# A change to a kernel

A Trainium2 kernel in raw Bass. Each change is traced through the code before it is run; then its result is given, and at the end why.

## The inputs

From the reference program:

~~~python
kernel_name = 'mk_prb_d1_jaxref_r8_0d6f52'
_drawn_inputs = setup_inputs
def setup_inputs(seed: int=0):
    np.random.seed(seed)
    _w = jnp.asarray
    def _L0_attn_setup():
        import jax, jax.numpy as jnp
        import numpy as np
        DIM_IN, DIM_K, DIM_V, N_QUERY = (128, 128, 128, 8)
        def _kaiming_uniform(key, shape):
            fan_in = shape[-2] if len(shape) > 1 else shape[-1]
            gain = 1.0 / np.sqrt(3.0)
            bound = gain * np.sqrt(3.0 / fan_in)
            return jax.random.uniform(key, shape, jnp.float32, -bound, bound)
        key = jax.random.key(seed)
        kx, kq, kk, kv, ko = jax.random.split(key, 5)
        x = jax.random.normal(kx, (4, 256, DIM_IN), dtype=jnp.float32)
        proj_q = _kaiming_uniform(kq, (N_QUERY, DIM_IN, DIM_K))
        proj_k = _kaiming_uniform(kk, (DIM_IN, DIM_K))
        proj_v = _kaiming_uniform(kv, (DIM_IN, DIM_V))
        proj_o = _kaiming_uniform(ko, (N_QUERY, DIM_IN, DIM_V))
        return {'x': x, 'proj_q': proj_q, 'proj_k': proj_k, 'proj_v': proj_v, 'proj_o': proj_o}
    _L0_attn_in = _L0_attn_setup()
    def _L0_ffn_setup():
        import jax, jax.numpy as jnp
        import numpy as np
        A, M, H = (4, 128, 128)
        E, N = (8, 512)
        key = jax.random.key(seed)
        kx, k1, k2 = jax.random.split(key, 3)
        x = jax.random.normal(kx, (A, M, H), dtype=jnp.float32)
        w1 = jax.random.normal(k1, (E, H, N), dtype=jnp.float32) * 0.02
        w2 = jax.random.normal(k2, (E, N, H), dtype=jnp.float32) * 0.02
        return {'x': x, 'w1': w1, 'w2': w2}
    _L0_ffn_in = _L0_ffn_setup()
    _d = {'L0_attn_x': _L0_attn_in['x'], 'L0_attn_proj_q': _L0_attn_in['proj_q'], 'L0_attn_proj_k': _L0_attn_in['proj_k'], 'L0_attn_proj_v': _L0_attn_in['proj_v'], 'L0_attn_proj_o': _L0_attn_in['proj_o'], 'L0_ffn_w1': _L0_ffn_in['w1'], 'L0_ffn_w2': _L0_ffn_in['w2']}
    _x0 = _d['L0_attn_x']
    _d['L0_attn_x'] = jax.random.normal(jax.random.fold_in(jax.random.key(seed), 1), (8, 1024, 128), dtype=_x0.dtype)
    del _x0
    return _d
def setup_inputs(seed=0):
    import zlib
    import numpy as np
    out = dict(_drawn_inputs(seed))
    spreads = {}
    factors = {}
    for name, (base, spread) in spreads.items():
        noise = np.random.default_rng([zlib.crc32(name.encode()), seed]).standard_normal(out[name].shape)
        drawn = base * np.exp(spread * noise) if base else spread * noise
        out[name] = jnp.asarray(drawn.astype(out[name].dtype))
    for name, factor in factors.items():
        out[name] = (out[name] * factor).astype(out[name].dtype)
    return out
~~~

## The kernel

This version passes the check below. Parts that the changes do not touch are left out, as marked.

~~~python
import math
import concourse.bass as bass
from concourse import mybir
from contextlib import ExitStack
F32, F16, U32 = mybir.dt.float32, mybir.dt.float16, mybir.dt.uint32
ALU = mybir.AluOpType
ACT = mybir.ActivationFunctionType
AX_X = mybir.AxisListType.X
P = 128
EPS = 1e-5
TINY = 2.0 ** -100
EXPONENT = 0x7F800000
LOG_BOOST = math.log(16.0)
def attention_ffn(nc, x, wq, wk, wv, wo, w1, w2, out):
    B, N, D = x.shape
    H = wq.shape[0]
    E, _, M = w1.shape
    assert D == P and N % 1024 == 0 and H == 8
    NT = N // P
    TILES = B * NT
    PAIRS = B * H
    UNITS = 2 * PAIRS
    HALF = N // 2
    HT = NT // 2
    STEPS = NT // 2
    MC = M // P
    YW = P + 2
    RING = 4
    AHEAD = NT + 1
    LN_END = TILES - AHEAD
    SEGMENTS = [
# ... lines 32 to 38 left out
    FFN_AT = 1
    x_tiles = x.rearrange("b (t p) d -> p (b t) d", p=P)
    out_tiles = out.rearrange("b (t p) d -> p (b t) d", p=P)
    ctx = ExitStack()
    with ctx:
        def sb(name, shape, dt):
            return ctx.enter_context(nc.sbuf_tensor(name, shape, dt))
        def pb(name, shape, dt=F32):
            return ctx.enter_context(nc.psum_tensor(name, shape, dt))
        def sem(name):
            return ctx.enter_context(nc.semaphore(name))
        xacc = sb("xacc", [P, TILES, D], F32)
        xn_hi = sb("xn_hi", [P, TILES, D], F16)
        xn_lo = sb("xn_lo", [P, TILES, D], F16)
        xT = sb("xT", [P, 2, TILES * P], F16)
        xn32 = sb("xn32", [P, D], F32)
        stats = sb("stats", [P, 6], F32)
        mean_var = sb("mean_var", [P, AHEAD + 1, 2], F32)
        var_eps = sb("var_eps", [P, AHEAD + 1], F32)
        rstd = sb("rstd", [P, AHEAD + 1], F32)
# ... lines 59 to 73 left out
        centre = sb("centre", [P, P], F32)
        g_hi = sb("g_hi", [P, RING * HALF], F16)
# ... lines 76 to 81 left out
        t_hi = sb("t_hi", [P, HALF], F16)
        t_lo = sb("t_lo", [P, HALF], F16)
# ... lines 84 to 87 left out
        wq_sb = pr32[:, 0, :].rearrange("p (h k) -> p h k", h=H)
        wo_sb = pr32[:, 1, :].rearrange("p (h k) -> p h k", h=H)
        wqT = pr32[:, 2, :].rearrange("p (h k) -> p h k", h=H)
        woT = pr32[:, 3, :]
        wkv = sb("wkv", [P, 2, P], F32)
        wkvT = sb("wkvT", [P, 2 * P], F32)
        w1T = sb("w1T", [P, 2, M], F32)
        boost = sb("boost", [P, 1], F32)
        scores = [pb(f"scores{n}", [P, 2 * HALF]) for n in range(2)]
        max_ps = pb("max_ps", [P, 2 * HALF])
        t_ps = pb("t_ps", [P, HALF])
        misc = pb("misc", [P, 512])
        misc16 = misc[:, :].bitcast(F16)
        max16 = max_ps[:, :].bitcast(F16)
        w_in, kv_in, x_in, x_in2 = sem("w_in"), sem("kv_in"), sem("x_in"), sem("x_in2")
        w1_in = [sem("w1_in0"), sem("w1_in1")]
        consts, slot_set = sem("consts"), sem("slot_set")
        transposed, evacuated, folded = sem("transposed"), sem("evacuated"), sem("folded")
        amax_ready, amax_spread, scales_a, scales, hi_ready, weights_ready = (
            sem(n) for n in ("amax_ready", "amax_spread", "scales_a", "scales", "hi_ready", "weights_ready"))
        ln_stats, ln_mean, ln_var, ln_rstd, ln_xn32, ln_hi, xn_ready = (
            sem(n) for n in ("ln_stats", "ln_mean", "ln_var", "ln_rstd", "ln_xn32", "ln_hi", "xn_ready"))
        xT_ps, xT_ready = sem("xT_ps"), sem("xT_ready")
        g_ps, g_hi_ready, g_lo_ready = sem("g_ps"), sem("g_hi_ready"), sem("g_lo_ready")
        max_scores, max_done = sem("max_scores"), sem("max_done")
        max_turned, max_negated, max_landed = sem("max_turned"), sem("max_negated"), sem("max_landed")
        scores_ready, exp_done, p_hi_ready, p_lo_ready = (
            sem(n) for n in ("scores_ready", "exp_done", "p_hi_ready", "p_lo_ready"))
        pv_done, t_hi_ready, t_lo_ready = sem("pv_done"), sem("t_hi_ready"), sem("t_lo_ready")
        y_ps, y_recip, y_recip_c, y_added = sem("y_ps"), sem("y_recip"), sem("y_recip_c"), sem("y_added")
# ... lines 118 to 121 left out
        block = ctx.enter_context(nc.Block())
        def x_hi(tile, count=1):
            return xT[:, 0, bass.ds(tile * P, count * P)]
        def x_lo(tile, count=1):
            return xT[:, 1, bass.ds(tile * P, count * P)]
        def g_slot(tensor, pair, half, at=0, width=HALF):
            return tensor[:, bass.ds((pair % 2) * (2 * HALF) + (half * HALF + at), width)]
        @block.sync
        def _(sp):
            sp.dma_start(xacc[:, 0:NT, :], x_tiles[:, 0:NT, :]).then_inc(x_in, 16)
            sp.dma_start(wkv[:, 0, :], wk).then_inc(kv_in, 16)
            sp.dma_start(wkv[:, 1, :], wv).then_inc(kv_in, 16)
            sp.dma_start(wo_sb, wo.rearrange("h d v -> d h v")).then_inc(w_in, 16)
            sp.dma_start(xacc[:, NT:TILES, :], x_tiles[:, NT:TILES, :]).then_inc(x_in2, 16)
            def load_expert(e):
                sp.dma_start(w1_e[:, e % 2, :], w1[e]).then_inc(w1_in[e % 2], 16)
                sp.dma_start(w2_e[:, e % 2, :, :], w2[e].rearrange("(c p) d -> p c d", p=P))\
                  .then_inc(w1_in[e % 2], 16)
            for e in range(2):
                load_expert(e)
            def ring_at(pair, half):
                return (pair % 2) * (2 * HALF) + half * HALF
# ... lines 144 to 151 left out
            def pair(p, ln, finish, g0, g1, maxima):
                odd_at, even_at = early(ring_at(p, 1)), early(ring_at(p + 1, 0))
                odd_negated, even_negated = early(2 * p + 2), early(2 * p + 3)
                if finish:
                    tile, done = early(p - H), early(p - (H - 1))
                    sp.wait_ge(tile_done, done)
                    sp.dma_start(out_tiles[:, bass.ds(tile, 1), :], xacc[:, bass.ds(tile, 1), :])\
                      .then_inc(stored, 16)
                put_max(odd_at, 1, odd_negated)
                if maxima:
                    put_max(even_at, 0, even_negated)
# ... lines 163 to 180 left out
        def _(pool):
            pool.memset(ident[:, :], 0.0).then_inc(consts, 1)
            pool.memset(minus_half[:, :], -0.5).then_inc(consts, 1)
            pool.wait_ge(consts, 1)
            pool.affine_select(out=ident[:, :], in_=ident[:, :], compare_op=ALU.not_equal, fill=1.0,
                               base=0, pattern=[[-1, P]], channel_multiplier=1).then_inc(consts, 1)
            pool.wait_ge(consts, 3)
            pool.tensor_copy(centre[:, :], ident[:, :]).then_inc(consts, 1)
            pool.tensor_copy(ident16[:, :], ident[:, :]).then_inc(consts, 1)
            pool.wait_ge(consts, 5)
            pool.memset(centre[0:1, :], -1.0).then_inc(consts, 1)
            pool.wait_ge(consts, 6)
            pool.memset(centre[0:1, 0:1], 0.0).then_inc(consts, 1)
            pool.wait_ge(ln_var, 1)
            pool.tensor_tensor(rstd[:, 0:AHEAD], var_eps[:, 0:AHEAD], minus_half[:, :], ALU.pow)\
                .then_inc(ln_rstd, AHEAD)
            pool.wait_ge(amax_ready, 2)
            pool.partition_all_reduce(amax_all[:, 0:2], amax[:, 0:2], P, bass.bass_isa.ReduceOp.max)\
                .then_inc(amax_spread, 1)
            def pair(p, ln, finish, g0, g1, maxima):
                for half in range(2):
                    for s in range(STEPS):
                        i = 2 * STEPS * p + STEPS * half + s
                        if ln and half == 0 and s == 3:
                            pool.wait_ge(ln_var, p + 2)
                            pool.tensor_tensor(rstd[:, AHEAD:AHEAD + 1], var_eps[:, AHEAD:AHEAD + 1],
                                               minus_half[:, 0:1], ALU.pow).then_inc(ln_rstd, 1)
                        pool.wait_ge(p_hi_ready, i + 1)
                        if not isinstance(i, int) or i >= RING:
                            pool.wait_ge(pv_done, i - (RING - 1))
                        pool.tensor_tensor(pr_lo[:, s % RING, :], pr32[:, s % RING, :],
                                           pr_hi[:, s % RING, :], ALU.subtract).then_inc(p_lo_ready, 1)
            for n, (first, last, *does) in enumerate(SEGMENTS):
                if last - first == 1:
                    pair(first, *does)
                else:
                    with pool.Fori(first, last) as p:
                        pair(p, *does)
                if n == FFN_AT:
                    pool.wait_ge(amax_ready, 3)
                    pool.partition_all_reduce(amax_all[:, 2:3], amax[:, 2:3], P,
                                              bass.bass_isa.ReduceOp.max).then_inc(amax_spread, 1)
        @block.scalar
        def _(act):
            act.dma_start(wq_sb, wq.rearrange("h d k -> d h k")).then_inc(w_in, 16)
            act.wait_ge(transposed, 1)
            act.activation(wqT, scores[0][:, :].rearrange("p (h k) -> p h k", h=H), ACT.Copy)\
               .then_inc(evacuated, 1)
            act.wait_ge(transposed, 3)
            act.activation(woT, scores[1][:, :], ACT.Copy).then_inc(evacuated, 1)
            act.wait_ge(scales, 1)
            act.activation(a_hi[:, :, :], scores[0][:, :].rearrange("p (h k) -> p h k", h=H), ACT.Copy,
                           scale=inv_scale[:, 0:1]).then_inc(hi_ready, 1)
            act.activation(c_hi[:, :, 0:P], scores[1][:, :].rearrange("p (h k) -> p h k", h=H), ACT.Copy,
                           scale=inv_scale[:, 1:2]).then_inc(hi_ready, 1)
            def g_high(source, pair, half, unit):
                act.wait_ge(g_ps, unit + 1)
                act.activation(g_slot(g_hi, pair, half), source, ACT.Copy).then_inc(g_hi_ready, 1)
            for u, source in enumerate((scores[0][:, 0:HALF], scores[0][:, HALF:2 * HALF], scores[1][:, 0:HALF])):
                g_high(source, u // 2, u % 2, u)
            def t_high(unit):
                act.wait_ge(pv_done, STEPS * (unit + 1))
                if not isinstance(unit, int) or unit > 0:
                    act.wait_ge(y_ps, 2 * unit)
                act.activation(t_hi[:, :], t_ps[:, :], ACT.Copy).then_inc(t_hi_ready, 1)
            def pair(p, ln, finish, g0, g1, maxima):
                start = isinstance(p, int) and p == 0
                for half in range(2):
                    u = 2 * p + half
                    for s in range(STEPS):
                        i = 2 * STEPS * p + STEPS * half + s
                        act.wait_ge(scores_ready, i + 1)
                        if not (start and half == 0):
                            act.wait_ge(p_lo_ready, i - (RING - 1))
                        act.activation(pr32[:, s % RING, :], scores[s % 2][:, :], ACT.Exp,
                                       bias=boost[:, 0:1], scale=scale[:, 0:1]).then_inc(exp_done, 1)
                        if s == 0 and (g0, g1)[half]:
                            g_high(misc[:, :], p + 1 + half, 1 - half, u + 3)
                        if s == 1 and not (start and half == 0):
                            t_high(u - 1)
                        act.wait_ge(exp_done, i + 1)
                        if not (start and half == 0):
                            act.wait_ge(pv_done, i - (RING - 1))
                        act.activation(pr_hi[:, s % RING, :], pr32[:, s % RING, :], ACT.Copy)\
                           .then_inc(p_hi_ready, 1)
            for n, (first, last, *does) in enumerate(SEGMENTS):
                if last - first == 1:
                    pair(first, *does)
                else:
                    with act.Fori(first, last) as p:
                        pair(p, *does)
                if n == FFN_AT:
                    for e in range(E):
                        act.wait_ge(w1_turned, e + 1)
                        if e >= 2:
                            act.wait_ge(f_ps, e - 1)
                        act.activation(w1T[:, e % 2, :], max_ps[:, (e % 2) * 512:(e % 2) * 512 + M], ACT.Copy)\
                           .then_inc(w1_evacuated, 1)
            t_high(UNITS - 1)
        @block.tensor
        def _(pe):
            def three_pass(dst, lhs_hi, lhs_lo, rhs_hi, rhs_lo, start=True, stop=True):
                pe.matmul(dst, lhs_hi, rhs_hi, start=start, stop=False)
                pe.matmul(dst, lhs_hi, rhs_lo, start=False, stop=False)
                return pe.matmul(dst, lhs_lo, rhs_hi, start=False, stop=stop)
            pe.wait_ge(consts, 7)
            pe.wait_ge(w_in, 32)
            pe.wait_ge(kv_in, 32)
            for h in range(H):
                last = pe.matmul(scores[0][:, h * P:(h + 1) * P], wq_sb[:, h, :], centre[:, :], start=True, stop=True)
            last.then_inc(transposed, 1)
            for n in range(2):
                last = pe.matmul(t_ps[:, n * P:(n + 1) * P], wkv[:, n, :], centre[:, :], start=True, stop=True)
            last.then_inc(transposed, 1)
            for h in range(H):
                last = pe.matmul(scores[1][:, h * P:(h + 1) * P], wo_sb[:, h, :], ident[:, :], start=True, stop=True)
            last.then_inc(transposed, 1)
            for t in range(AHEAD):
                pe.wait_ge(xn_ready, t + 1)
                dst = (max16[:, t * 2 * P:(t + 1) * 2 * P] if t < NT else misc16[:, 0:2 * P])
                pe.transpose(dst[:, 0:P], xn_hi[:, t, :], ident16[:, :])
                last = pe.transpose(dst[:, P:2 * P], xn_lo[:, t, :], ident16[:, :])
                if t in (HT - 1, NT - 1, AHEAD - 1):
                    last.then_inc(xT_ps, 1)
            pe.wait_ge(evacuated, 3)
            for h in range(H):
                last = pe.matmul(scores[0][:, h * P:(h + 1) * P], wqT[:, h, :], wkvT[:, 0:P], start=True, stop=True)
            last.then_inc(folded, 1)
            for n in range(2):
                last = pe.matmul(scores[1][:, n * 512:(n + 1) * 512], wkvT[:, P:2 * P],
                                 woT[:, n * 512:(n + 1) * 512], start=True, stop=True)
            last.then_inc(folded, 1)
            def batch_tile(pair):
                return (pair // H) * NT
            def project(dst, pair, half):
                tile = batch_tile(pair) + half * HT
                h = pair % H
                a_h, a_l = a_hi[:, bass.ds(h, 1), :], a_lo[:, bass.ds(h, 1), :]
                three_pass(dst, a_h, a_l, x_hi(tile, HT), x_lo(tile, HT)).then_inc(g_ps, 1)
            def max_tile(dst, pair, half, t):
                queries = g_slot(g_hi, pair, half, t * P, P)
                for n in range(2):
                    last = pe.matmul(dst[:, n * HALF:(n + 1) * HALF], queries,
                                     x_hi(batch_tile(pair) + n * HT, HT), start=True, stop=True)
                last.then_inc(max_scores, 1)
            def turn_max(unit, slot):
                pe.wait_ge(max_done, HT * (unit + 1))
                pe.transpose(misc16[0:HT, 0:P], row_max[:, slot, :], ident16[:, :]).then_inc(max_turned, 1)
            pe.wait_ge(weights_ready, 2)
            pe.wait_ge(xT_ready, AHEAD)
            for u, dst in enumerate((scores[0][:, 0:HALF], scores[0][:, HALF:2 * HALF], scores[1][:, 0:HALF])):
                project(dst, u // 2, u % 2)
            for j in range(2 * HT):
                if j == 0:
                    pe.wait_ge(g_lo_ready, 3)
                if j >= 3:
                    pe.wait_ge(max_done, j - 2)
                max_tile((max_ps, scores[0], scores[1])[j % 3], 0, j // HT, j % HT)
            turn_max(0, 0)
            def weigh(k_pair, k_step, ring):
                tile = batch_tile(k_pair) + 2 * k_step
                for j in range(2):
                    first, last = k_step == 0 and j == 0, k_step == STEPS - 1 and j == 1
                    keys_hi, keys_lo = xn_hi[:, bass.ds(tile + j, 1), :], xn_lo[:, bass.ds(tile + j, 1), :]
                    p_hi, p_lo = pr_hi[:, ring, j * HALF:(j + 1) * HALF], pr_lo[:, ring, j * HALF:(j + 1) * HALF]
                    done = three_pass(t_ps[:, :], keys_hi, keys_lo, p_hi, p_lo, start=first, stop=last)
                done.then_inc(pv_done, 1)
            def head_out(pair, g):
                c_h, c_l = c_hi[:, bass.ds(pair % H, 1), :], c_lo[:, bass.ds(pair % H, 1), :]
                for q in range(2):
                    cols = slice((2 * g + q) * P, (2 * g + q + 1) * P)
                    last = three_pass(misc[:, q * 256:q * 256 + YW], t_hi[:, cols], t_lo[:, cols], c_h, c_l)
                last.then_inc(y_ps, 1)
            def ffn(dst, tile):
                return three_pass(dst, x_hi(tile), x_lo(tile), f_hi[:, :], f_lo[:, :])
            def pair(p, ln, finish, g0, g1, maxima):
                start = isinstance(p, int) and p == 0
                for half in range(2):
# ... lines 359 to 362 left out
                    for s in range(STEPS):
# ... lines 364 to 370 left out
                            last = three_pass(scores[s % 2][:, j * HALF:(j + 1) * HALF], x_hi(tile), x_lo(tile),
                                              g_slot(g_hi, p, half), g_slot(g_lo, p, half))
                        last.then_inc(scores_ready, 1)
                        if s == 0 and has_g:
                            if begun and not (start and half == 1):
                                pe.wait_ge(y_added, 2 * u - 2)
                            else:
                                pe.wait_ge(max_negated, 1)
                            pe.wait_ge(xT_ready, p + AHEAD if ln else TILES)
                            project(misc[:, :], p + 1 + half, 1 - half)
                        if s == 1 and (half == 0 or maxima):
                            if half == 0 and finish:
                                pe.wait_ge(tile_done, p - (H - 1))
                            elif half == 1 and ln:
                                pe.wait_ge(xT_ready, p + AHEAD + 1)
                            elif has_g:
                                pe.wait_ge(g_lo_ready, u + 4)
                            turn_max(u + 1, 1 - half)
                        if s == 3 and begun:
                            pe.wait_ge(y_added, 2 * u - 1)
                            head_out(before, 1)
                        if maxima:
                            if s == 0:
                                pe.wait_ge(g_lo_ready, u + 3)
                            pe.wait_ge(max_done, HT * (u + 2) + s)
                            max_tile(max_ps, p + 1, half, s)
                        if begun or s >= 2:
                            pe.wait_ge(p_lo_ready, i - 1)
                            if s == 2 and begun:
                                pe.wait_ge(t_lo_ready, u)
                            if s < 2:
                                weigh(before, s + 2, (s + 2) % RING)
                            else:
                                weigh(p, s - 2, (s + 2) % RING)
                        if s == 0 and half == 0 and finish:
                            if has_g:
                                pe.wait_ge(g_lo_ready, u + 4)
                            else:
                                pe.wait_ge(y_added, 2 * u - 2)
                            pe.wait_ge(weights_ready, 3)
                            ffn(misc[:, 0:D], p - H).then_inc(ffn_ps, 1)
                        if s == 0 and half == 1 and ln:
                            pe.wait_ge(g_lo_ready, u + 4)
                            pe.wait_ge(xn_ready, p + AHEAD + 1)
                            pe.transpose(misc16[:, 0:P], xn_hi[:, bass.ds(p + AHEAD, 1), :], ident16[:, :])
                            pe.transpose(misc16[:, P:2 * P], xn_lo[:, bass.ds(p + AHEAD, 1), :], ident16[:, :])\
                              .then_inc(xT_ps, 1)
                        if s == 2 and begun:
                            if half == 0 or maxima:
                                pe.wait_ge(max_negated, u + 2)
                            head_out(before, 0)
            def fold_ffn():
                for e in range(E + 1):
                    if e < E:
                        pe.wait_ge(w1_in[e % 2], 32 * (e // 2 + 1))
                        if e == 0:
                            pe.wait_ge(max_done, HT * (2 * H + 2))
                        if e >= 2:
                            pe.wait_ge(w1_evacuated, e - 1)
# ... lines 430 to 465 left out
        def _(dve):
            dve.memset(xn_hi[:, :, 0:1], 1.0).then_inc(slot_set, 1)
            dve.memset(xn_lo[:, :, 0:1], 0.0).then_inc(slot_set, 1)
            dve.memset(boost[:, :], LOG_BOOST).then_inc(slot_set, 1)
            dve.memset(c_hi[:, :, P:YW], 0.0).then_inc(slot_set, 1)
            dve.memset(c_lo[:, :, P:YW], 0.0).then_inc(slot_set, 1)
            dve.wait_ge(slot_set, 5)
            dve.memset(c_hi[0:1, :, P:P + 1], 1.0).then_inc(slot_set, 1)
            def tile_stats(t, slot, count):
                dve.bn_stats(stats[:, :], xacc[:, bass.ds(t, 1), :]).then_inc(ln_stats, 1)
                if isinstance(t, int):
                    dve.wait_ge(ln_stats, count)
                    tile_mean(slot)
            def tile_mean(slot):
                dve.bn_aggr(mean_var[:, slot, :], stats[:, :]).then_inc(ln_mean, 1)
            def normalise(t, slot, count):
                dve.tensor_scalar(xn32[:, 1:D], xacc[:, bass.ds(t, 1), 1:D], mean_var[:, slot, 0:1],
                                  rstd[:, slot:slot + 1], ALU.subtract, ALU.mult).then_inc(ln_xn32, 1)
                dve.wait_ge(ln_xn32, count)
                dve.tensor_copy(xn_hi[:, bass.ds(t, 1), 1:D], xn32[:, 1:D]).then_inc(ln_hi, 1)
                dve.wait_ge(ln_hi, count)
                dve.tensor_tensor(xn_lo[:, bass.ds(t, 1), 1:D], xn32[:, 1:D], xn_hi[:, bass.ds(t, 1), 1:D],
                                  ALU.subtract).then_inc(xn_ready, 1)
            dve.wait_ge(x_in, 16)
            for t in range(AHEAD):
                if t == NT:
                    dve.wait_ge(x_in2, 16)
                if t > 0:
                    dve.wait_ge(ln_mean, t)
                tile_stats(t, t, t + 1)
            dve.wait_ge(ln_mean, AHEAD)
            dve.tensor_scalar_add(var_eps[:, 0:AHEAD], mean_var[:, 0:AHEAD, 1], EPS).then_inc(ln_var, 1)
            dve.wait_ge(transposed, 2)
            dve.tensor_copy(wkvT[:, :], t_ps[:, 0:2 * P]).then_inc(evacuated, 1)
            dve.wait_ge(ln_rstd, AHEAD)
            for t in range(AHEAD):
                if t > 0:
                    dve.wait_ge(xn_ready, t)
                normalise(t, t, t + 1)
            def power_of_two(n0, n1, done):
                dve.tensor_scalar_max(amax_floor[:, n0:n1], amax_all[:, n0:n1], TINY).then_inc(scales_a, 1)
                dve.wait_ge(scales_a, 2 * done + 1)
# ... lines 508 to 532 left out
            def g_low(source, pair, half, unit):
                dve.wait_ge(g_hi_ready, unit + 1)
                dve.tensor_tensor(g_slot(g_lo, pair, half), source, g_slot(g_hi, pair, half), ALU.subtract)\
                   .then_inc(g_lo_ready, 1)
            def take_max(source, unit, slot, t):
                dve.wait_ge(max_scores, HT * unit + t + 1)
                dve.reduce_max(row_max[:, slot, t:t + 1], source, AX_X).then_inc(max_done, 1)
            def negate_max(unit, slot):
                dve.wait_ge(max_turned, unit + 1)
                if not isinstance(unit, int) or unit >= 2:
                    dve.wait_ge(max_landed, 16 * (unit - 1))
                dve.tensor_scalar_mul(minus_max[:, slot, :], misc16[0:HT, 0:P], -1.0).then_inc(max_negated, 1)
            for u, source in enumerate((scores[0][:, 0:HALF], scores[0][:, HALF:2 * HALF], scores[1][:, 0:HALF])):
                g_low(source, u // 2, u % 2, u)
            for j in range(2 * HT):
                take_max((max_ps, scores[0], scores[1])[j % 3][:, :], j // HT, j // HT, j % HT)
            negate_max(0, 0)
            def add_head(first_tile, g, count):
                dve.wait_ge(y_ps, count + 1)
                if not isinstance(count, int) or count > 0:
                    dve.wait_ge(y_added, count)
                dve.reciprocal(recip[:, :], misc[:, :].rearrange("p (q c) -> p q c", c=256)[:, :, P]).then_inc(y_recip, 1)
                dve.wait_ge(y_recip, count + 1)
                dve.tensor_scalar(recip_c[:, :], recip[:, :], scale[:, 1:2], None, ALU.mult).then_inc(y_recip_c, 1)
                dve.wait_ge(y_recip_c, count + 1)
                for q in range(2):
                    acc = xacc[:, bass.ds(first_tile + (2 * g + q), 1), :]
                    last = dve.scalar_tensor_tensor(out=acc, in0=misc[:, q * 256:q * 256 + D], scalar=recip_c[:, q:q + 1],
                                                    in1=acc, op0=ALU.mult, op1=ALU.add)
                last.then_inc(y_added, 1)
            def pair(p, ln, finish, g0, g1, maxima):
                start = isinstance(p, int) and p == 0
                for half in range(2):
                    u = 2 * p + half
                    begun = not (start and half == 0)
                    before = ((p - 1 + half) // H) * NT + (1 - half) * HT
                    for s in range(STEPS):
                        if s == 1 and (half == 0 or maxima):
                            negate_max(u + 1, 1 - half)
                        if s == 3 and begun:
                            add_head(before, 1, 2 * u - 1)
                        if s == 2 and half == 0 and ln:
                            dve.wait_ge(ln_stats, p + AHEAD + 1)
                        if maxima:
                            take_max(max_ps[:, :], u + 2, half, s)
                        if s == 2 and half == 0 and ln and not start:
                            tile_mean(AHEAD)
                        if s == 0 and (g0, g1)[half]:
                            g_low(misc[:, :], p + 1 + half, 1 - half, u + 3)
                        if s == 0 and half == 0 and finish:
                            dve.wait_ge(ffn_ps, p - (H - 1))
                            dve.wait_ge(y_added, 2 * u - 2)
                            tile = xacc[:, bass.ds(p - H, 1), :]
                            dve.scalar_tensor_tensor(out=tile, in0=misc[:, 0:D], scalar=scale[:, 2:3], in1=tile,
                                                     op0=ALU.mult, op1=ALU.add).then_inc(tile_done, 1)
                        if s == 0 and half == 1 and ln:
                            dve.wait_ge(xT_ps, p + 4)
                            dve.tensor_copy(xT[:, :, bass.ds((p + AHEAD) * P, P)],
                                            misc16[:, 0:2 * P].rearrange("p (k c) -> p k c", k=2)).then_inc(xT_ready, 1)
                        if s == 1 and begun:
                            dve.wait_ge(t_hi_ready, u)
                            dve.tensor_tensor(t_lo[:, :], t_ps[:, :], t_hi[:, :], ALU.subtract).then_inc(t_lo_ready, 1)
                        if s == 1 and half == 0 and ln:
                            dve.wait_ge(ln_mean, p + AHEAD)
                            tile_stats(p + AHEAD, AHEAD, p + AHEAD + 1)
                        if s == 2 and half == 0 and ln:
                            dve.wait_ge(ln_mean, p + AHEAD + 1)
                            dve.tensor_scalar_add(var_eps[:, AHEAD:AHEAD + 1], mean_var[:, AHEAD, 1:2], EPS)\
                               .then_inc(ln_var, 1)
                        if s == 2 and begun:
                            add_head(before, 0, 2 * u - 2)
                        if s == 3 and half == 0 and ln:
                            dve.wait_ge(ln_rstd, p + AHEAD + 1)
                            dve.wait_ge(xn_ready, p + AHEAD)
                            normalise(p + AHEAD, AHEAD, p + AHEAD + 1)
            for n, (first, last_pair, *does) in enumerate(SEGMENTS):
                if last_pair - first == 1:
                    pair(first, *does)
# ... lines 611 to 635 left out
_INS = ['L0_attn_x', 'L0_attn_proj_q', 'L0_attn_proj_k', 'L0_attn_proj_v', 'L0_attn_proj_o', 'L0_ffn_w1', 'L0_ffn_w2']
def kernel(**inputs):
# ... lines 638 to 643 left out
    for name in _INS:
        a = _np.ascontiguousarray(inputs[name])
        arrays[f"in_{name}_dram"] = a
        args.append(nc.dram_tensor(f"in_{name}_dram", a.shape, _mybir.dt.from_np(a.dtype), kind="ExternalInput").ap())
    shape = inputs['L0_attn_x'].shape
    args.append(nc.dram_tensor("out_0_dram", shape, _mybir.dt.float32, kind="ExternalOutput").ap())
# ... lines 650 to 653 left out
~~~

## The check

Each version is built for the chip and then run in the instruction-level simulator with its race detector on. The run must end, and the outputs must be finite and agree with the reference within bounds. A version can fail by a data race, a semaphore race, a deadlock, NaN or inf, wrong values, a read of memory that it has not written, or a refusal by the build. The simulator fills memory that was never written with NaN and refuses most reads of bytes that still belong to an earlier tile. The race detector takes semaphore waits and drains, with what follows from them, as order. Queue order serves between TensorE's matmuls and transposes, except in the row-tile case below; on another engine it does not order a compute instruction's write after an earlier compute instruction's read, whatever the distance. It also counts as data races, when nothing orders them, two engines on one PSUM bank and 32-partition quadrant, reads included; two matmuls from different row tiles of one tiling mode into one bank and quadrant; and two Pool instructions in which different Q7 cores both read or both write the same 16 partitions, the cores being counted from each operand's start partition. A wait on an engine's compute instruction covers its earlier compute instructions. Most reads of SBUF or PSUM bytes last written under another tensor's name are refused, padding included.

## Change 1, to the kernel above

~~~diff
--- before.py
+++ after.py
@@ -51,8 +51,8 @@
         xn_hi = sb("xn_hi", [P, TILES, D], F16)
         xn_lo = sb("xn_lo", [P, TILES, D], F16)
         xT = sb("xT", [P, 2, TILES * P], F16)
-        xn32 = sb("xn32", [P, D], F32)
-        stats = sb("stats", [P, 6], F32)
+        xn32 = sb("xn32", [P, AHEAD, D], F32)
+        stats = sb("stats", [P, AHEAD + 1, 6], F32)
         mean_var = sb("mean_var", [P, AHEAD + 1, 2], F32)
         var_eps = sb("var_eps", [P, AHEAD + 1], F32)
         rstd = sb("rstd", [P, AHEAD + 1], F32)
@@ -99,10 +99,12 @@
         misc = pb("misc", [P, 512])
         misc16 = misc[:, :].bitcast(F16)
         max16 = max_ps[:, :].bitcast(F16)
-        w_in, kv_in, x_in, x_in2 = sem("w_in"), sem("kv_in"), sem("x_in"), sem("x_in2")
+        q_in, o_in, kv_in = sem("q_in"), sem("o_in"), sem("kv_in")
+        x_in, x_in2 = sem("x_in"), sem("x_in2")
         w1_in = [sem("w1_in0"), sem("w1_in1")]
         consts, slot_set = sem("consts"), sem("slot_set")
-        transposed, evacuated, folded = sem("transposed"), sem("evacuated"), sem("folded")
+        transposed, evacuated, kv_ready, folded = (
+            sem(n) for n in ("transposed", "evacuated", "kv_ready", "folded"))
         amax_ready, amax_spread, scales_a, scales, hi_ready, weights_ready = (
             sem(n) for n in ("amax_ready", "amax_spread", "scales_a", "scales", "hi_ready", "weights_ready"))
         ln_stats, ln_mean, ln_var, ln_rstd, ln_xn32, ln_hi, xn_ready = (
@@ -128,11 +130,10 @@
             return tensor[:, bass.ds((pair % 2) * (2 * HALF) + (half * HALF + at), width)]
         @block.sync
         def _(sp):
-            sp.dma_start(xacc[:, 0:NT, :], x_tiles[:, 0:NT, :]).then_inc(x_in, 16)
             sp.dma_start(wkv[:, 0, :], wk).then_inc(kv_in, 16)
             sp.dma_start(wkv[:, 1, :], wv).then_inc(kv_in, 16)
-            sp.dma_start(wo_sb, wo.rearrange("h d v -> d h v")).then_inc(w_in, 16)
-            sp.dma_start(xacc[:, NT:TILES, :], x_tiles[:, NT:TILES, :]).then_inc(x_in2, 16)
+            sp.dma_start(xacc[:, 0:AHEAD, :], x_tiles[:, 0:AHEAD, :]).then_inc(x_in, 16)
+            sp.dma_start(xacc[:, AHEAD:TILES, :], x_tiles[:, AHEAD:TILES, :]).then_inc(x_in2, 16)
             def load_expert(e):
                 sp.dma_start(w1_e[:, e % 2, :], w1[e]).then_inc(w1_in[e % 2], 16)
                 sp.dma_start(w2_e[:, e % 2, :, :], w2[e].rearrange("(c p) d -> p c d", p=P))\
@@ -222,8 +223,9 @@
                                               bass.bass_isa.ReduceOp.max).then_inc(amax_spread, 1)
         @block.scalar
         def _(act):
-            act.dma_start(wq_sb, wq.rearrange("h d k -> d h k")).then_inc(w_in, 16)
-            act.wait_ge(transposed, 1)
+            act.dma_start(wq_sb, wq.rearrange("h d k -> d h k")).then_inc(q_in, 16)
+            act.dma_start(wo_sb, wo.rearrange("h d v -> d h v")).then_inc(o_in, 16)
+            act.wait_ge(transposed, 2)
             act.activation(wqT, scores[0][:, :].rearrange("p (h k) -> p h k", h=H), ACT.Copy)\
                .then_inc(evacuated, 1)
             act.wait_ge(transposed, 3)
@@ -236,7 +238,7 @@
             def g_high(source, pair, half, unit):
                 act.wait_ge(g_ps, unit + 1)
                 act.activation(g_slot(g_hi, pair, half), source, ACT.Copy).then_inc(g_hi_ready, 1)
-            for u, source in enumerate((scores[0][:, 0:HALF], scores[0][:, HALF:2 * HALF], scores[1][:, 0:HALF])):
+            for u, source in enumerate((scores[0][:, 0:HALF], scores[0][:, HALF:2 * HALF], t_ps[:, :])):
                 g_high(source, u // 2, u % 2, u)
             def t_high(unit):
                 act.wait_ge(pv_done, STEPS * (unit + 1))
@@ -254,8 +256,6 @@
                             act.wait_ge(p_lo_ready, i - (RING - 1))
                         act.activation(pr32[:, s % RING, :], scores[s % 2][:, :], ACT.Exp,
                                        bias=boost[:, 0:1], scale=scale[:, 0:1]).then_inc(exp_done, 1)
-                        if s == 0 and (g0, g1)[half]:
-                            g_high(misc[:, :], p + 1 + half, 1 - half, u + 3)
                         if s == 1 and not (start and half == 0):
                             t_high(u - 1)
                         act.wait_ge(exp_done, i + 1)
@@ -263,6 +263,8 @@
                             act.wait_ge(pv_done, i - (RING - 1))
                         act.activation(pr_hi[:, s % RING, :], pr32[:, s % RING, :], ACT.Copy)\
                            .then_inc(p_hi_ready, 1)
+                        if s == 0 and (g0, g1)[half]:
+                            g_high(misc[:, :], p + 1 + half, 1 - half, u + 3)
             for n, (first, last, *does) in enumerate(SEGMENTS):
                 if last - first == 1:
                     pair(first, *does)
@@ -284,17 +286,28 @@
                 pe.matmul(dst, lhs_hi, rhs_lo, start=False, stop=False)
                 return pe.matmul(dst, lhs_lo, rhs_hi, start=False, stop=stop)
             pe.wait_ge(consts, 7)
-            pe.wait_ge(w_in, 32)
             pe.wait_ge(kv_in, 32)
+            for n in range(2):
+                last = pe.matmul(t_ps[:, n * P:(n + 1) * P], wkv[:, n, :], centre[:, :], start=True, stop=True)
+            last.then_inc(transposed, 1)
+            pe.wait_ge(q_in, 16)
             for h in range(H):
                 last = pe.matmul(scores[0][:, h * P:(h + 1) * P], wq_sb[:, h, :], centre[:, :], start=True, stop=True)
             last.then_inc(transposed, 1)
-            for n in range(2):
-                last = pe.matmul(t_ps[:, n * P:(n + 1) * P], wkv[:, n, :], centre[:, :], start=True, stop=True)
-            last.then_inc(transposed, 1)
+            pe.wait_ge(o_in, 16)
             for h in range(H):
                 last = pe.matmul(scores[1][:, h * P:(h + 1) * P], wo_sb[:, h, :], ident[:, :], start=True, stop=True)
             last.then_inc(transposed, 1)
+            pe.wait_ge(kv_ready, 1)
+            pe.wait_ge(evacuated, 1)
+            for h in range(H):
+                last = pe.matmul(scores[0][:, h * P:(h + 1) * P], wqT[:, h, :], wkvT[:, 0:P], start=True, stop=True)
+            last.then_inc(folded, 1)
+            pe.wait_ge(evacuated, 2)
+            for n in range(2):
+                last = pe.matmul(scores[1][:, n * 512:(n + 1) * 512], wkvT[:, P:2 * P],
+                                 woT[:, n * 512:(n + 1) * 512], start=True, stop=True)
+            last.then_inc(folded, 1)
             for t in range(AHEAD):
                 pe.wait_ge(xn_ready, t + 1)
                 dst = (max16[:, t * 2 * P:(t + 1) * 2 * P] if t < NT else misc16[:, 0:2 * P])
@@ -302,14 +315,6 @@
                 last = pe.transpose(dst[:, P:2 * P], xn_lo[:, t, :], ident16[:, :])
                 if t in (HT - 1, NT - 1, AHEAD - 1):
                     last.then_inc(xT_ps, 1)
-            pe.wait_ge(evacuated, 3)
-            for h in range(H):
-                last = pe.matmul(scores[0][:, h * P:(h + 1) * P], wqT[:, h, :], wkvT[:, 0:P], start=True, stop=True)
-            last.then_inc(folded, 1)
-            for n in range(2):
-                last = pe.matmul(scores[1][:, n * 512:(n + 1) * 512], wkvT[:, P:2 * P],
-                                 woT[:, n * 512:(n + 1) * 512], start=True, stop=True)
-            last.then_inc(folded, 1)
             def batch_tile(pair):
                 return (pair // H) * NT
             def project(dst, pair, half):
@@ -328,15 +333,16 @@
                 pe.transpose(misc16[0:HT, 0:P], row_max[:, slot, :], ident16[:, :]).then_inc(max_turned, 1)
             pe.wait_ge(weights_ready, 2)
             pe.wait_ge(xT_ready, AHEAD)
-            for u, dst in enumerate((scores[0][:, 0:HALF], scores[0][:, HALF:2 * HALF], scores[1][:, 0:HALF])):
+            for u, dst in enumerate((scores[0][:, 0:HALF], scores[0][:, HALF:2 * HALF], t_ps[:, :])):
                 project(dst, u // 2, u % 2)
             for j in range(2 * HT):
-                if j == 0:
-                    pe.wait_ge(g_lo_ready, 3)
-                if j >= 3:
-                    pe.wait_ge(max_done, j - 2)
-                max_tile((max_ps, scores[0], scores[1])[j % 3], 0, j // HT, j % HT)
-            turn_max(0, 0)
+                if j % HT == 0:
+                    pe.wait_ge(g_hi_ready, j // HT + 1)
+                if j >= 2:
+                    pe.wait_ge(max_done, j - 1)
+                max_tile((max_ps, scores[1])[j % 2], 0, j // HT, j % HT)
+                if j == HT:
+                    turn_max(0, 0)
             def weigh(k_pair, k_step, ring):
                 tile = batch_tile(k_pair) + 2 * k_step
                 for j in range(2):
@@ -371,14 +377,7 @@
                             last = three_pass(scores[s % 2][:, j * HALF:(j + 1) * HALF], x_hi(tile), x_lo(tile),
                                               g_slot(g_hi, p, half), g_slot(g_lo, p, half))
                         last.then_inc(scores_ready, 1)
-                        if s == 0 and has_g:
-                            if begun and not (start and half == 1):
-                                pe.wait_ge(y_added, 2 * u - 2)
-                            else:
-                                pe.wait_ge(max_negated, 1)
-                            pe.wait_ge(xT_ready, p + AHEAD if ln else TILES)
-                            project(misc[:, :], p + 1 + half, 1 - half)
-                        if s == 1 and (half == 0 or maxima):
+                        if s == 2 and (half == 0 or maxima):
                             if half == 0 and finish:
                                 pe.wait_ge(tile_done, p - (H - 1))
                             elif half == 1 and ln:
@@ -386,12 +385,9 @@
                             elif has_g:
                                 pe.wait_ge(g_lo_ready, u + 4)
                             turn_max(u + 1, 1 - half)
-                        if s == 3 and begun:
-                            pe.wait_ge(y_added, 2 * u - 1)
-                            head_out(before, 1)
                         if maxima:
                             if s == 0:
-                                pe.wait_ge(g_lo_ready, u + 3)
+                                pe.wait_ge(g_hi_ready, u + 3)
                             pe.wait_ge(max_done, HT * (u + 2) + s)
                             max_tile(max_ps, p + 1, half, s)
                         if begun or s >= 2:
@@ -402,14 +398,21 @@
                                 weigh(before, s + 2, (s + 2) % RING)
                             else:
                                 weigh(p, s - 2, (s + 2) % RING)
-                        if s == 0 and half == 0 and finish:
+                        if s == 0 and has_g:
+                            if begun and not (start and half == 1):
+                                pe.wait_ge(y_added, 2 * u - 2)
+                            else:
+                                pe.wait_ge(max_negated, 1)
+                            pe.wait_ge(xT_ready, p + AHEAD if ln else TILES)
+                            project(misc[:, :], p + 1 + half, 1 - half)
+                        if s == 1 and half == 0 and finish:
                             if has_g:
                                 pe.wait_ge(g_lo_ready, u + 4)
                             else:
                                 pe.wait_ge(y_added, 2 * u - 2)
                             pe.wait_ge(weights_ready, 3)
                             ffn(misc[:, 0:D], p - H).then_inc(ffn_ps, 1)
-                        if s == 0 and half == 1 and ln:
+                        if s == 1 and half == 1 and ln:
                             pe.wait_ge(g_lo_ready, u + 4)
                             pe.wait_ge(xn_ready, p + AHEAD + 1)
                             pe.transpose(misc16[:, 0:P], xn_hi[:, bass.ds(p + AHEAD, 1), :], ident16[:, :])
@@ -419,6 +422,9 @@
                             if half == 0 or maxima:
                                 pe.wait_ge(max_negated, u + 2)
                             head_out(before, 0)
+                        if s == 3 and begun:
+                            pe.wait_ge(y_added, 2 * u - 1)
+                            head_out(before, 1)
             def fold_ffn():
                 for e in range(E + 1):
                     if e < E:
@@ -471,37 +477,34 @@
             dve.memset(c_lo[:, :, P:YW], 0.0).then_inc(slot_set, 1)
             dve.wait_ge(slot_set, 5)
             dve.memset(c_hi[0:1, :, P:P + 1], 1.0).then_inc(slot_set, 1)
-            def tile_stats(t, slot, count):
-                dve.bn_stats(stats[:, :], xacc[:, bass.ds(t, 1), :]).then_inc(ln_stats, 1)
-                if isinstance(t, int):
-                    dve.wait_ge(ln_stats, count)
-                    tile_mean(slot)
             def tile_mean(slot):
-                dve.bn_aggr(mean_var[:, slot, :], stats[:, :]).then_inc(ln_mean, 1)
-            def normalise(t, slot, count):
-                dve.tensor_scalar(xn32[:, 1:D], xacc[:, bass.ds(t, 1), 1:D], mean_var[:, slot, 0:1],
+                dve.bn_aggr(mean_var[:, slot, :], stats[:, slot, :]).then_inc(ln_mean, 1)
+            def normalise(tile, slot, row):
+                dve.tensor_scalar(xn32[:, row, 1:D], xacc[:, bass.ds(tile, 1), 1:D], mean_var[:, slot, 0:1],
                                   rstd[:, slot:slot + 1], ALU.subtract, ALU.mult).then_inc(ln_xn32, 1)
+            def split_high(tile, tiles, count):
                 dve.wait_ge(ln_xn32, count)
-                dve.tensor_copy(xn_hi[:, bass.ds(t, 1), 1:D], xn32[:, 1:D]).then_inc(ln_hi, 1)
+                dve.tensor_copy(xn_hi[:, bass.ds(tile, tiles), 1:D], xn32[:, 0:tiles, 1:D]).then_inc(ln_hi, tiles)
+            def split_low(tile, tiles, count):
                 dve.wait_ge(ln_hi, count)
-                dve.tensor_tensor(xn_lo[:, bass.ds(t, 1), 1:D], xn32[:, 1:D], xn_hi[:, bass.ds(t, 1), 1:D],
-                                  ALU.subtract).then_inc(xn_ready, 1)
+                dve.tensor_tensor(xn_lo[:, bass.ds(tile, tiles), 1:D], xn32[:, 0:tiles, 1:D],
+                                  xn_hi[:, bass.ds(tile, tiles), 1:D], ALU.subtract).then_inc(xn_ready, tiles)
+            dve.wait_ge(transposed, 1)
+            dve.tensor_copy(wkvT[:, :], t_ps[:, 0:2 * P]).then_inc(kv_ready, 1)
             dve.wait_ge(x_in, 16)
             for t in range(AHEAD):
-                if t == NT:
-                    dve.wait_ge(x_in2, 16)
-                if t > 0:
-                    dve.wait_ge(ln_mean, t)
-                tile_stats(t, t, t + 1)
+                dve.bn_stats(stats[:, t, :], xacc[:, t, :]).then_inc(ln_stats, 1)
+            for t in range(AHEAD):
+                dve.wait_ge(ln_stats, t + 1)
+                tile_mean(t)
             dve.wait_ge(ln_mean, AHEAD)
             dve.tensor_scalar_add(var_eps[:, 0:AHEAD], mean_var[:, 0:AHEAD, 1], EPS).then_inc(ln_var, 1)
-            dve.wait_ge(transposed, 2)
-            dve.tensor_copy(wkvT[:, :], t_ps[:, 0:2 * P]).then_inc(evacuated, 1)
             dve.wait_ge(ln_rstd, AHEAD)
             for t in range(AHEAD):
-                if t > 0:
-                    dve.wait_ge(xn_ready, t)
-                normalise(t, t, t + 1)
+                normalise(t, t, t)
+            split_high(0, AHEAD, AHEAD)
+            split_low(0, AHEAD, AHEAD)
+            dve.wait_ge(x_in2, 16)
             def power_of_two(n0, n1, done):
                 dve.tensor_scalar_max(amax_floor[:, n0:n1], amax_all[:, n0:n1], TINY).then_inc(scales_a, 1)
                 dve.wait_ge(scales_a, 2 * done + 1)
@@ -542,11 +545,12 @@
                 if not isinstance(unit, int) or unit >= 2:
                     dve.wait_ge(max_landed, 16 * (unit - 1))
                 dve.tensor_scalar_mul(minus_max[:, slot, :], misc16[0:HT, 0:P], -1.0).then_inc(max_negated, 1)
-            for u, source in enumerate((scores[0][:, 0:HALF], scores[0][:, HALF:2 * HALF], scores[1][:, 0:HALF])):
-                g_low(source, u // 2, u % 2, u)
             for j in range(2 * HT):
-                take_max((max_ps, scores[0], scores[1])[j % 3][:, :], j // HT, j // HT, j % HT)
-            negate_max(0, 0)
+                take_max((max_ps, scores[1])[j % 2][:, :], j // HT, j // HT, j % HT)
+                if j == HT:
+                    negate_max(0, 0)
+                    for u, source in enumerate((scores[0][:, 0:HALF], scores[0][:, HALF:2 * HALF], t_ps[:, :])):
+                        g_low(source, u // 2, u % 2, u)
             def add_head(first_tile, g, count):
                 dve.wait_ge(y_ps, count + 1)
                 if not isinstance(count, int) or count > 0:
@@ -567,44 +571,48 @@
                     begun = not (start and half == 0)
                     before = ((p - 1 + half) // H) * NT + (1 - half) * HT
                     for s in range(STEPS):
-                        if s == 1 and (half == 0 or maxima):
+                        ahead = ln and half == 0
+                        if s == 1 and (g0, g1)[half]:
+                            g_low(misc[:, :], p + 1 + half, 1 - half, u + 3)
+                        if s == 2 and (half == 0 or maxima):
                             negate_max(u + 1, 1 - half)
-                        if s == 3 and begun:
-                            add_head(before, 1, 2 * u - 1)
-                        if s == 2 and half == 0 and ln:
+                        if s == 1 and ahead:
                             dve.wait_ge(ln_stats, p + AHEAD + 1)
                         if maxima:
                             take_max(max_ps[:, :], u + 2, half, s)
-                        if s == 2 and half == 0 and ln and not start:
+                        if s == 0 and ahead:
+                            dve.wait_ge(ln_mean, p + AHEAD)
+                            dve.bn_stats(stats[:, AHEAD, :], xacc[:, bass.ds(p + AHEAD, 1), :]).then_inc(ln_stats, 1)
+                        if s == 1 and ahead:
                             tile_mean(AHEAD)
-                        if s == 0 and (g0, g1)[half]:
-                            g_low(misc[:, :], p + 1 + half, 1 - half, u + 3)
-                        if s == 0 and half == 0 and finish:
+                        if s == 1 and begun:
+                            dve.wait_ge(t_hi_ready, u)
+                            dve.tensor_tensor(t_lo[:, :], t_ps[:, :], t_hi[:, :], ALU.subtract).then_inc(t_lo_ready, 1)
+                        if s == 1 and half == 0 and finish:
                             dve.wait_ge(ffn_ps, p - (H - 1))
                             dve.wait_ge(y_added, 2 * u - 2)
                             tile = xacc[:, bass.ds(p - H, 1), :]
                             dve.scalar_tensor_tensor(out=tile, in0=misc[:, 0:D], scalar=scale[:, 2:3], in1=tile,
                                                      op0=ALU.mult, op1=ALU.add).then_inc(tile_done, 1)
-                        if s == 0 and half == 1 and ln:
+                        if s == 1 and half == 1 and ln:
                             dve.wait_ge(xT_ps, p + 4)
                             dve.tensor_copy(xT[:, :, bass.ds((p + AHEAD) * P, P)],
                                             misc16[:, 0:2 * P].rearrange("p (k c) -> p k c", k=2)).then_inc(xT_ready, 1)
-                        if s == 1 and begun:
-                            dve.wait_ge(t_hi_ready, u)
-                            dve.tensor_tensor(t_lo[:, :], t_ps[:, :], t_hi[:, :], ALU.subtract).then_inc(t_lo_ready, 1)
-                        if s == 1 and half == 0 and ln:
-                            dve.wait_ge(ln_mean, p + AHEAD)
-                            tile_stats(p + AHEAD, AHEAD, p + AHEAD + 1)
-                        if s == 2 and half == 0 and ln:
+                        if s == 1 and ahead:
                             dve.wait_ge(ln_mean, p + AHEAD + 1)
                             dve.tensor_scalar_add(var_eps[:, AHEAD:AHEAD + 1], mean_var[:, AHEAD, 1:2], EPS)\
                                .then_inc(ln_var, 1)
                         if s == 2 and begun:
                             add_head(before, 0, 2 * u - 2)
-                        if s == 3 and half == 0 and ln:
+                        if s == 3 and begun:
+                            add_head(before, 1, 2 * u - 1)
+                        if s == 3 and ahead:
                             dve.wait_ge(ln_rstd, p + AHEAD + 1)
                             dve.wait_ge(xn_ready, p + AHEAD)
-                            normalise(p + AHEAD, AHEAD, p + AHEAD + 1)
+                            normalise(p + AHEAD, AHEAD, 0)
+                            split_high(p + AHEAD, 1, p + AHEAD + 1)
+                        if s == 0 and half == 1 and ln:
+                            split_low(p + AHEAD, 1, p + AHEAD + 1)
             for n, (first, last_pair, *does) in enumerate(SEGMENTS):
                 if last_pair - first == 1:
                     pair(first, *does)
~~~

### Trace

1. The hunks, in order.
- `xn32` becomes `[P, AHEAD, D]` and `stats` `[P, AHEAD + 1, 6]`.
- `w_in` is split into `q_in` and `o_in`; `kv_ready` is new.
- SP: `wk` and `wv` load first, `x_in` covers 9 tiles, `wo` moves to the Activation queue.
- ScalarE: new semaphore counts, unit 2 read from `t_ps`, `g_high` after `pr_hi`.
- TensorE setup: kv, q, o transposes, folding, then x transposes; maxima alternate `max_ps` and `scores[1]`; `turn_max(0, 0)` at j == 4.
- TensorE pair: `turn_max` at s == 2, `project` after `weigh`, ffn and x transposes at s == 1, second head last.
- VectorE setup: batched LayerNorm; the three `g_low` calls move behind `negate_max(0, 0)`.
- VectorE pair: `g_low` at s == 1, `negate_max` at s == 2, LayerNorm steps earlier, `split_low` in half 1.

2. Sizes: N = 1024, so NT = 8, HT = 4, STEPS = 4, HALF = 512, AHEAD = 9, TILES = 64. PSUM takes 2+2+2+1+1 = 8 banks and is unchanged. SBUF grows by 8·512 + 9·24 = 4312 bytes per partition; the total cannot be formed, as several allocations are left out.

3. Can setup deadlock? The kv product gives `transposed` 1, q gives 2, o gives 3. VectorE waits 1 and raises `kv_ready`; ScalarE waits 2 and 3 and raises `evacuated` to 2. The first fold waits `kv_ready` 1 and `evacuated` 1, the second `evacuated` 2. Each producer runs without needing the folds. `scores[0]` is refilled only after `wqT` was read from it, and `scores[1]` only after `woT`. Closed by those waits.

4. Batched LayerNorm. Nine `bn_stats` write nine rows; `tile_mean(t)` waits `ln_stats` t+1. `ln_mean` 9 precedes `var_eps`, and `ln_rstd` 9 precedes the nine `normalise`, each with its own `xn32` row. `split_high` waits `ln_xn32` 9 and adds 9 to `ln_hi`; `split_low` waits 9 and adds 9 to `xn_ready`. TensorE waits up to `xn_ready` 9. Column 0 was set under `slot_set` 5. Every same-engine read-after-write has its wait, which the Trainium skill's VectorE page requires.

5. The later tiles, at p = 0: `bn_stats` row 9 after `ln_mean` 9; `tile_mean(9)` after `ln_stats` 10; `var_eps` after `ln_mean` 10; Pool waits `ln_var` 2; `normalise` waits `ln_rstd` 10 and `xn_ready` 9; `split_high` waits `ln_xn32` 10, `split_low` `ln_hi` 10. At p = 20 the same counts are 29 and 30. `xn32` row 0 is reused after `xn_ready` p+9, which the previous `split_low` raises. `mean_var` row 9 is rewritten after the previous `ln_xn32` wait. Tiles from 9 upward are covered by `x_in2`.

6. Is `t_ps` safe as unit 2's projection? `kv_ready` frees it from the kv copy. Its next writer is `weigh(0, 0)` at p = 0, s = 2. By then TensorE has passed `max_done` 6 at j = 7. VectorE issues the `g_low` calls before take_max(5), so that wait covers all three. ScalarE's reads precede them through `g_hi_ready` 3. No bank conflict arises there.

7. The maxima: j = 2 waits `max_done` 1, j = 7 waits 6, so each of the two buffers is free on reuse. `scores[0]` is free for pair 0 because of the cover in step 6. `scores[1]` holds j = 7; for p = 0 with maxima, s = 0 waits `max_done` 8 before step 1's scores. `turn_max(0, 0)` waits `max_done` 4; VectorE reaches take_max(4), then waits `max_turned` 1, which follows. There is no cycle.

8. Who uses `max_negated` 1? VectorE now issues take_max(0) to take_max(4), then `negate_max(0, 0)`, and only then `g_low` for units 0, 1, 2. The old order was all `g_low` first. In addition the old TensorE loop waited `g_lo_ready` 3 at j == 0, so a raised `max_negated` implied that every setup `g_lo` was complete. That implication is gone.

9. Where does the negated maximum go? SP has `ring_at(pair, half)`, returning `(pair % 2) * (2 * HALF) + half * HALF`, exactly the offset that `g_slot` forms, and `put_max(odd_at, 1, odd_negated)` takes that offset, a slot of `minus_max` and a `max_negated` count. `centre` has column 0 and row 0 arranged for a constant channel, `xn_hi[:, :, 0:1]` is 1.0, and the Exp has only the constant `boost` as bias. The printed score product reads only `x_hi`, `x_lo`, `g_hi` and `g_lo`. So the maximum can enter through row 0 of a g tensor. The body of `put_max` and its first call are left out; which of the two tensors and any further wait are not visible.

10. Consequence for unit 0. After `max_negated` reaches 1, the transfer into row 0 of offset 0..511 may begin. VectorE next runs `g_slot(g_lo, 0, 0) = source - g_slot(g_hi, 0, 0)` over all partitions. If the target is `g_lo`, two writers meet at partition 0. If it is `g_hi`, the transfer overwrites bytes that `g_low` still reads. `g_low` waits only `g_hi_ready` 1; `max_landed` is not waited there. The printed call passes a count of `max_negated` and none of `g_lo_ready`, so nothing printed orders the pair.

11. Does the same occur for unit 1? `negate_max(1, 1)` runs at unit 0, s = 2, after the setup `g_low` calls and after g_low(3) at s = 1. In the middle, unit u+1 is negated at unit u while `g_low` handles u+3. Only unit 0 is exposed.

12. The steady misc chain. `project` at s = 0 waits `y_added` 2u-2, raised by the previous s = 3. ffn and x transposes wait `g_lo_ready` u+4; VectorE does that `g_low` first at s = 1. `turn_max` at s = 2 waits `tile_done`, `xT_ready` or `g_lo_ready`; head 0 waits `max_negated` u+2, head 1 `y_added` 2u-1. In unit 1 `project` waits just `max_negated` 1, but the earlier `max_done` 11 at unit 0, s = 3 covers negate_max(1), which is issued before take_max at s = 2.

13. Deadlock in a unit: VectorE's `g_low` at s = 1 needs `g_hi_ready` u+4, which needs `project` after `weigh(before, 2)`; that needs `p_lo_ready` of older steps. `t_lo` needs `t_hi`, which needs `weigh` at s = 1, issued before ffn. SP handles `tile_done` before `put_max`, matching s = 1 before s = 2. No cycle shows.

14. Forecast: the one open pair is unit 0's transfer of the negated maximum against the moved `g_low` of unit 0. It is met in setup, before any output. Since an unseen wait in SP's first `put_max` call would close it, some chance of passing remains; on the printed lines a data race is expected, with wrong scores for unit 0 as its possible effect.

Verdict before the run: it fails with a data race (chance of passing: 32 in 100).

### Result

The version failed with a data race.

~~~text
RaceCondition: Single-core race (core 0)
WRITE(g_hi) without proper synchronization with prior op READ(g_hi) which is DVE instruction #54, but this WRITE is only synchronized with DVE instructions through #53. The current op is SDMA packets on HWDGE queue of SP (qSPDynamicHW) engines 0,1,2,3 (#7 on engine 0).
Prior Instruction I-3551 : DVE TensorTensor wait:S[g_hi_ready]>=1 out=[dt.float16@g_lo_set:[[2048, 128], [1, 512]]] in=[dt.float32@scores0_set:[[1024, 128], [1, 512]], dt.float16@g_hi_set:[[2048, 128], [1, 512]]] op=AluOpType.subtract  update:S[g_lo_ready]++1
Current Instruction I-61 :  SP DMACopy wait:S[max_negated]>=1 out=[dt.float16@g_hi_set:[[2048, 1], [128, 4], [1, 128]]] in=[dt.float16@minus_max_set:[[256, 4], [1, 1], [1, 128]]] queue=qSPDynamicHW mode=Copy oob_is_err=True cce_op=AluOpType.bypass single_packet=False ant_dge_precooked=False  update:S[max_landed]+=16
~~~

## Trying a fix

Step 10 found this fault in its `g_hi` form: DVE #54 is unit 0's `g_low`, still reading `g_hi`. SP's I-61 waits only `max_negated` 1, which covers DVE through #53, before overwriting row 0. Issuing all three `g_low` calls before `negate_max(0, 0)` restores cover.

~~~diff
--- before.py
+++ after.py
@@ -549,7 +549,7 @@
                 take_max((max_ps, scores[1])[j % 2][:, :], j // HT, j // HT, j % HT)
                 if j == HT:
-                    negate_max(0, 0)
                     for u, source in enumerate((scores[0][:, 0:HALF], scores[0][:, HALF:2 * HALF], t_ps[:, :])):
                         g_low(source, u // 2, u % 2, u)
+                    negate_max(0, 0)
             def add_head(first_tile, g, count):
                 dve.wait_ge(y_ps, count + 1)
~~~

`max_negated` 1 now covers every setup read of `g_hi` by VectorE. The three `g_low` calls need only `g_hi_ready` 1 to 3, which do not depend on the negation, so no wait cycle or count change arises. `take_max(5)` still follows them, keeping the cover for `t_ps` and `scores[0]`. The remaining risk is a later fault in the reordered pair loop or in left-out lines, hidden by this early stop. Chance of passing: 80 in 100.

The patched version passed the check.

The run confirms that `g_low` before `negate_max(0, 0)` removes the race, with nothing behind it; the patched version was not run on a chip. It cures the fault: the `g_hi` reads now lie under `max_negated` 1. Only unit 0's call needed moving; those of units 1 and 2 use other slots, so the patch gives up the negation's place ahead of them. The maxima loop keeps its other changes.

## Why change 1 failed

The rule that decides the case is the check's own: a wait on an engine's compute instruction covers its earlier compute instructions, and none issued after it. Before the change all three `g_low` calls preceded `negate_max(0, 0)`, and TensorE's `pe.wait_ge(g_lo_ready, 3)` preceded the maxima.

A chip could be harmed: the Trainium skill's overview page says engines run in parallel and synchronize only through semaphores. If the DMA landed first, row 0 of unit 0's `g_lo` would hold a difference from the negated maximum. Whether timing lets that happen was not run.

The trace in hindsight. The forecast was right. Step 8 decided it, by asking what `max_negated` 1 still implies once the `g_low` calls stand behind `negate_max(0, 0)`; step 10 followed that to the unordered pair.

Steps 9 and 10 rested on the left-out body and first call of `put_max`, and left open whether the target is `g_hi` or `g_lo`, and whether another wait exists. The message settles both: the target is `g_hi`, and the printed DMA shows only the `max_negated` wait. Step 10's first alternative, "two writers meet at partition 0", is not what happened; its second is.

Step 11's "Only unit 0 is exposed" agrees with the runs: the patched version changes no order in the pair loop and passes. Step 12's cover through `max_done` 11 recounts correctly, provided the first segment has `maxima`.

To carry over. When work is moved behind an instruction whose semaphore releases a DMA or another engine, list every read and write of the bytes that the released work writes, every write of the bytes that it reads and, where another engine's released work touches PSUM, every access to the same bank and quadrant, reads included, which this count used to cover. Check that each is still issued before that instruction or is ordered in some other way.
